# A change to a kernel

A Trainium2 kernel in raw Bass. Each change is traced through the code before it is run; then its result is given, and at the end why.

## The inputs

From the reference program:

~~~python
kernel_name = 'mk_early_fusion_d2_tok_img512_r4_1bf166'
~~~

The reference program's inputs, by name, type and shape:

~~~text
x: float32 [32, 3, 96, 96]
txt: float32 [32, 77, 128]
L0_tok_W_main: float32 [64, 768]
L0_tok_b_main: float32 [64]
L0_tok_W_sx: float32 [16, 768]
L0_tok_b_sx: float32 [16]
L0_tok_W_sy: float32 [16, 768]
L0_tok_b_sy: float32 [16]
L0_tok_ln_g: float32 [128]
L0_tok_ln_b: float32 [128]
L0_attn_qkv1_w: float32 [128, 384]
L0_attn_qkv2_w: float32 [128, 384]
L0_attn_proj_w: float32 [128, 128]
L0_attn_conv1_w: float32 [16, 6]
L0_attn_conv1_b: float32 [16]
L0_attn_conv2_w: float32 [4, 16]
L0_attn_conv2_b: float32 [4]
L0_attn_chain_logit: float32 []
L0_ffn_Wg: float32 [128, 8]
L0_ffn_W1: float32 [8, 128, 256]
L0_ffn_b1: float32 [8, 256]
L0_ffn_W2: float32 [8, 256, 128]
L0_ffn_b2: float32 [8, 128]
L1_attn_Wq: float32 [128, 128]
L1_attn_bq: float32 [128]
L1_attn_Wk: float32 [128, 128]
L1_attn_bk: float32 [128]
L1_attn_Wv: float32 [128, 128]
L1_attn_bv: float32 [128]
L1_attn_Wo: float32 [128, 128]
L1_attn_bo: float32 [128]
L1_attn_rel_k: float32 [137, 16]
L1_attn_rel_v: float32 [137, 16]
L1_ffn_router_w: float32 [128, 8]
L1_ffn_router_b: float32 [8]
L1_ffn_Wi: float32 [8, 128, 512]
L1_ffn_Wh: float32 [8, 128, 512]
L1_ffn_b: float32 [8, 512]
L1_ffn_Wo: float32 [8, 128, 128]
L1_ffn_bo: float32 [8, 128]
~~~

## The kernel

This version passes the check below. Parts that the changes do not touch are left out, as marked.

~~~python
from contextlib import ExitStack, contextmanager
import numpy as np
import concourse.bass as bass
from concourse import mybir
F32 = mybir.dt.float32
F16 = mybir.dt.float16
ALU = mybir.AluOpType
ACT = mybir.ActivationFunctionType
AX_X = mybir.AxisListType.X
B = 32
NT = 36
TX = 77
N = NT + TX
D = 128
H = 8
DK = D // H
# ... lines 17 to 20 left out
    def __init__(self, engine, sem, loop=0, per=0):
        self.engine, self.sem, self.base, self.per, self.n = engine, sem, loop * per, per, 0
# ... lines 23 to 141 left out
def norm_and_turn(nc, name, h, hT, ps, ident, eps, hn=None):
    with Phase(nc, name) as ph:
# ... lines 144 to 148 left out
        with ph.block() as block:
# ... lines 150 to 164 left out
            def _(act):
                act.wait_ge(var_ready, 1)
                act.activation(t["std"][:], t["var"][:], ACT.Sqrt, bias=eps[0:N]).then_inc(std_ready, 1)
                for k in range(B // 4):
                    act.wait_ge(turned, k + 1)
                    act.activation(hT[:, 4 * k:4 * k + 4, :], ps[:, k, 0:4 * N].rearrange("p (b n) -> p b n", n=N),
                                   ACT.Copy).then_inc(moved, 1)
# ... lines 172 to 175 left out
def after(engine, sem, count):
    if count > 0:
        engine.wait_ge(sem, count)
def logic_attention(nc, h, hT, ps, ident, dram):
# ... lines 180 to 184 left out
    PV, FIRST = N + DK, 6
    CA, CB, GA, X, Y = 0, 2, 4, 6, 7
    SCORED = (1, 3, 4, 6)
    maps = nc.dram_tensor("la_maps", (SAVED, N, C, W), F32, kind="Internal").ap()
    with Phase(nc, "la") as ph:
# ... lines 190 to 195 left out
        b1, b2, w_chain = sb("b1", [128, 1]), sb("b2", [128, 1]), sb("w_chain", [N, 1])
# ... lines 197 to 200 left out
        P, PT = sb("P", [N, 2, 2, H, PV]), sb("PT", [N, 2, W])
        S, ST = sb("S", [N, 4, 2, W]), sb("ST", [N, 2, W])
# ... lines 203 to 208 left out
        T, ych, yT = sb("T", [N, D]), sb("ych", [128, 4, N]), sb("yT", [128, N])
        top, total, inv = sb("top", [N, 2, H]), sb("total", [N, 2 * H]), sb("inv", [N, 2 * H])
        mix_top, mix_total, mix_inv = sb("mix_top", [N, H]), sb("mix_total", [N, H]), sb("mix_inv", [N, H])
        names = ("consts_in zeroed act_setup dve_setup qk_made qk_ready S_made half_made S_out ST_out top_ready shifted "
                 "conv_made hid_ready gate_made opened_ready PT_made PT1_out PT2_out V_made V_ready prod_made tail_made ln_ready tail_logged "
                 "T_ready chain_made ych_step ych_ready ET_made ET_ready base_made y_step yT_ready out_made added "
# ... lines 215 to 226 left out
        def ok(b):
            return 0 <= b < B
# ... lines 229 to 232 left out
        def banks(bank, parts=N):
# ... lines 234 to 238 left out
        def scored():
            return ps[0:N, X:X + 2, 0:HALF].rearrange("p k (s m) -> p k s m", s=4)
# ... lines 241 to 244 left out
        with ph.block() as block:
            @block.sync
            def _(sp):
                for tile, name in loads:
                    sp.dma_start(tile[:], dram[name]).then_inc(s["consts_in"], 16)
                sp.dma_start(w_chain[:], dram["la_chain"].partition_broadcast(N)).then_inc(s["consts_in"], 16)
# ... lines 251 to 269 left out
                        for hf in range(2):
                            x = slice(hf * HALF, (hf + 1) * HALF)
                            if g < G:
                                sp.dma_start(gate[g:G * R:G, :, x], opened[hf:128:2, pair % 2, i, :])\
                                  .then_inc(gates_in[pair % 2], 16)
                            else:
                                sp.dma_start(gate[G * R:N, :, x], opened[hf:8:2, pair % 2, i, :])\
                                  .then_inc(gates_in[pair % 2], 16)
                for p in range(-3, B):
                    n, f, z = p + 1, p + 2, p + 3
                    if ok(n):
                        sp.wait_ge(S_saved[n % 2], 64 * (n // 2 + 1))
                        sp.wait_ge(ln_saved[n % 2], 64 * (n // 2 + 1))
                        maps_in(n, 0)
                        last_row_in(n)
                        for g in range(1, 4):
                            maps_in(n, g)
                    if ok(p):
                        gates_out(p, 0)
                    if ok(n):
                        maps_in(n, 4)
                        maps_in(n, 5)
                    if ok(p):
                        gates_out(p, 1)
                    if ok(z):
                        sp.wait_ge(s["ST_out"], 2 * z + 2)
                        save(z, 2, ST[:], S_saved)
                    if ok(n):
                        maps_in(n, 6)
                    if ok(p):
                        gates_out(p, 2)
                    if ok(z):
                        sp.wait_ge(s["S_out"], 2 * z + 2)
                        save(z, 0, S[:, z % 4], S_saved)
                    if ok(p):
                        gates_out(p, 3)
                    if ok(f):
                        sp.wait_ge(s["ln_ready"], 2 * f + 1)
                        save(f, 4, Cr[:, f % 3:f % 3 + 1], ln_saved)
                        sp.wait_ge(s["ln_ready"], 2 * f + 2)
                        sp.wait_ge(s["tail_logged"], f + 1)
                        save(f, 5, Cl[:].unsqueeze(1), ln_saved)
            @block.gpsimd
            def _(pool):
                pool.memset(pairs[:], 0.0).then_inc(s["zeroed"], 1)
                pool.memset(left[:], 0.0).then_inc(s["zeroed"], 1)
                for p in PERIODS:
                    m, c, f, z = p - 1, p, p + 2, p + 3
                    if ok(f):
                        pool.wait_ge(s["inv_ready"], f + 1)
                        for i in range(2):
                            x = P[:, f % 2, i, :, 0:N]
                            pool.tensor_tensor(x, x, per_head(inv[:, i * H:(i + 1) * H]), ALU.mult).then_inc(s["P_ready"], 1)
                    if ok(c):
                        after(pool, s["soft_ready"], c)
                        pool.tensor_tensor(diff[:], S[:, c % 4, 1], S[:, c % 4, 0], ALU.subtract).then_inc(s["diff_ready"], 1)
                    if ok(m):
                        pool.wait_ge(s["mix_step"], 5 * m + 3)
                        pool.tensor_tensor(soft[:], soft[:], Cr[:, m % 3], ALU.add).then_inc(s["two_terms"], 1)
                    if ok(z):
                        for i in range(2):
                            pool.wait_ge(s["top_ready"], 2 * z + i + 1)
                            if i == 0:
                                after(pool, s["tail_made"], z - 1)
                            pool.tensor_tensor(P[:, z % 2, i, :, 0:N], by_head(S[:, z % 4, i]), per_head(top[:, i]),
                                               ALU.subtract).then_inc(s["shifted"], 1)
                    if ok(m):
                        pool.wait_ge(s["E_inv"], m + 1)
                        x = by_head(mix[:, m % 2])
                        pool.tensor_tensor(x, x, per_head(mix_inv[:]), ALU.mult).then_inc(s["E_ready"], 1)
            @block.tensor
            def _(pe):
                def conv(c, g):
                    slot = (G * c + g) % RING
                    if g == G:
                        pe.wait_ge(left_in[c % 2], 16 * (c // 2 + 1))
                    else:
                        pe.wait_ge(ring[slot], 16 * ((G * c + g) // RING + 1))
                    for i in range(4 if g < G else 1):
                        u = 2 * g + i // 2
# ... lines 350 to 356 stand in the diff
                        for hf in range(2):
                            x = slice(hf * HALF, (hf + 1) * HALF)
                            mm = pe.matmul(ps[64 * hf:64 * hf + 64, CA + i, 0:HALF], w1[rows].rearrange("p r o -> p (r o)"),
                                           left[:, c % 2, x] if g == G else pairs[rows, slot, x], start=True, stop=True)
                        if i % 2 or g == G:
                            mm.then_inc(s["conv_made"], 1)
                def gates(c, g):
                    if g % 2 == 0:
                        after(pe, s["opened_ready"], PAIRS * c + g // 2)
                    if g == 0:
                        after(pe, s["ET_ready"], c - 2)
                        after(pe, s["qk_ready"], min(c + 4, B))
                    pe.wait_ge(s["hid_ready"], UNITS * c + (2 * g + 2 if g < G else UNITS))
                    for i in range(4 if g < G else 1):
                        mm = pe.matmul(ps[32 * i:32 * i + 32, GA + g % 2, 0:HALF], w2[:].rearrange("p r c k -> p (r c k)"),
                                       hid[:, (2 * g + i // 2) % 4, i % 2, :], start=True, stop=True)
                    mm.then_inc(s["gate_made"], 1)
                def score(z, i, part):
                    if part == 0:
                        if i == 0:
                            pe.wait_ge(s["qk_ready"], z + 1)
                            after(pe, s["ych_ready"], z - 1)
                            after(pe, s["added"], z - 5)
                        elif i < 3:
                            pe.wait_ge(s["ST_out"], 2 * z + i)
                        else:
                            pe.wait_ge(s["S_out"], 2 * z + 1)
                    else:
                        pe.wait_ge(s["half_made"], 4 * z + i + 1)
                    for t in range(2):
                        for bank in range(2):
                            j = 2 * part + bank
                            rows = slice(32 * j, 32 * j + 32)
                            sides = k[rows, col(t)], q[rows, i % 2, col(t)]
                            mm = pe.matmul(ps[0:N, X + bank, col(2 * t + part)], *(sides if i < 2 else sides[::-1]),
                                           start=True, stop=True)
                    mm.then_inc(s["S_made"] if part else s["half_made"], 1)
# ... lines 394 to 400 stand in the diff
                def values(f):
                    pe.wait_ge(s["S_out"], 2 * min(f + 2, B))
                    pe.matmul(ps[0:N, X, 0:2 * D], hT[:, f, :], w_v[:], start=True, stop=True).then_inc(s["V_made"], 1)
                def right_product(f):
                    pe.wait_ge(s["PT1_out"], f + 1)
                    for hd in range(H):
                        mm = pe.matmul(ps[0:N, CB + hd // HB, col(hd % HB)], PT[:, 0, col(hd)], P[:, f % 2, 1, hd, 0:N],
                                       start=True, stop=True)
                    mm.then_inc(s["prod_made"], 1)
                def left_product(f):
                    pe.wait_ge(s["PT2_out"], f + 1)
                    pe.wait_ge(s["V_ready"], f + 1)
                    for hd in range(H):
                        bank, at = (CA + hd // 3, hd % 3) if hd < FIRST else (X, hd - FIRST)
                        mm = pe.matmul(ps[0:N, bank, at * PV:(at + 1) * PV], PT[:, 1, col(hd)], P[:, f % 2, 0, hd, :],
                                       start=True, stop=True)
                        if hd == FIRST - 1:
                            mm.then_inc(s["prod_made"], 1)
                    mm.then_inc(s["tail_made"], 1)
                def turn_mix(e):
                    pe.wait_ge(s["E_ready"], e + 1)
                    after(pe, s["opened_ready"], PAIRS * min(e + 3, B))
                    after(pe, s["qk_ready"], min(e + 6, B))
                    for hd in range(H):
                        tr = pe.transpose(ps[0:N, GA + hd // HB, col(hd % HB)], mix[:, e % 2, col(hd)], ident[0:N, 0:N])
                    tr.then_inc(s["ET_made"], 1)
                def attend(bank, values_of, weights):
                    for t in range(2):
                        for j in range(4):
                            mm = pe.matmul(ps[32 * j:32 * j + 32, bank, col(t)], values_of[:, 32 * j:32 * j + 32],
                                           weights[:, col(2 * j + t)], start=True, stop=True)
                    return mm
                def chain(b):
                    pe.wait_ge(s["T_ready"], 2 * b + 2)
                    attend(X, T[:], PT[:, 0]).then_inc(s["chain_made"], 1)
                def base(e):
                    pe.wait_ge(s["ET_ready"], e + 1)
                    after(pe, s["added"], e)
                    after(pe, s["S_out"], 2 * min(e + 6, B))
                    attend(Y, V1[:, e % 5], ET[:]).then_inc(s["base_made"], 1)
                def project(b):
                    after(pe, s["ET_ready"], b - 5)
                    after(pe, s["opened_ready"], PAIRS * min(b - 3, B))
                    for side, w in enumerate((w_n, w_m)):
                        for t in range(2):
                            mm = pe.matmul(ps[:, GA, col(2 * side + t)], w[:, t, :], hT[:, b, :], start=True, stop=True)
                    mm.then_inc(s["qk_made"], 1)
                def output(e):
                    pe.wait_ge(s["yT_ready"], e + 1)
                    pe.matmul(ps[0:N, Y, 256:256 + D], yT[:], w_out[:], start=True, stop=True).then_inc(s["out_made"], 1)
                pe.wait_ge(s["consts_in"], ALL_IN)
                pe.wait_ge(s["dve_setup"], 6)
                for p in PERIODS:
                    e, f = p - 2, p + 2
                    for g in range(STEPS):
                        if ok(p):
                            conv(p, g)
                        if g == 0 and ok(p + 1):
                            chain(p + 1)
                        if ok(p) and g:
                            gates(p, g - 1)
# ... lines 462 to 472 stand in the diff
                    if ok(e):
                        turn_mix(e)
                    if ok(f):
                        left_product(f)
                    if ok(e):
                        base(e)
                    if ok(p + 4):
                        project(p + 4)
                    if ok(e):
                        output(e)
            @block.scalar
            def _(act):
                def units(c, u):
                    act.wait_ge(s["conv_made"], UNITS * c + u + 1)
                    if u >= 4:
                        act.wait_ge(s["gate_made"], STEPS * c + (u - 4) // 2 + 1)
                    else:
                        after(act, s["gate_made"], STEPS * c - (1 if u < 2 else 0))
                    bank, n = (CA, CB)[u % 2], 2 if u < 2 * G else 1
                    act.activation(hid[:, u % 4, 0:n], ps[:, bank:bank + n, 0:HALF], ACT.Gelu_apprx_tanh, bias=b1[:])\
                       .then_inc(s["hid_ready"], 1)
                def open_gates(c, pair):
                    act.wait_ge(s["gate_made"], STEPS * c + 2 * pair + 2)
                    after(act, gates_in[pair % 2], 64 * ((PAIRS * c + pair) // 2))
                    act.activation(opened[:, pair % 2], ps[:, GA:GA + 2, 0:HALF], ACT.Tanh, bias=b2[:], scale=0.5)\
                       .then_inc(s["opened_ready"], 1)
                def turned_scores(z, i):
                    act.wait_ge(s["S_made"], 4 * z + i + 1)
                    if i == 0 and z >= 1:
                        act.wait_ge(S_saved[(z - 1) % 2], 64 * ((z - 1) // 2 + 1))
                    act.activation(as_scored(ST[:, i]), scored(), ACT.Copy).then_inc(s["ST_out"], 1)
                def turned_softmax(f):
                    act.wait_ge(s["PT_made"], 2 * f + 1)
                    after(act, s["chain_made"], f)
                    act.activation(two(PT[:, 0]), banks(CB), ACT.Copy).then_inc(s["PT1_out"], 1)
                def raise_mix(m):
                    act.wait_ge(s["mixed"], m + 1)
                    act.activation(mix[:, m % 2], mix[:, m % 2], ACT.Exp, scale=0.5).then_inc(s["E_raised"], 1)
                def raise_scores(z):
                    act.wait_ge(s["shifted"], 2 * z + 2)
                    x = P[:, z % 2].rearrange("p i h n -> p (i h) n")[:, :, 0:N]
                    act.activation(x, x, ACT.Exp).then_inc(s["P_raised"], 1)
                def raise_difference(c):
                    act.wait_ge(s["abs_ready"], c + 1)
                    act.activation(soft[:], soft[:], ACT.Exp, scale=-1.0).then_inc(s["abs_raised"], 1)
                def softplus(c):
                    act.wait_ge(s["abs_raised"], c + 1)
                    act.activation(soft[:], soft[:], ACT.Ln, bias=one[0:N]).then_inc(s["soft_logged"], 1)
                def log_right(f):
# ... lines 522 to 542 stand in the diff
                for p in PERIODS:
                    m, f, z = p - 1, p + 2, p + 3
                    for u in range(UNITS):
                        if ok(p):
                            units(p, u)
                            if u in (5, 9, 13):
                                open_gates(p, (u - 5) // 4)
                        if ok(z) and u in (3, 7):
                            turned_scores(z, u // 7)
                    if ok(p):
                        open_gates(p, 3)
                    if ok(f):
                        turned_softmax(f)
                    act.preload_act_table_set("natural_log_exp_and_others")
                    if ok(m):
                        raise_mix(m)
                    if ok(z):
                        raise_scores(z)
                    if ok(p):
# ... lines 562 to 571 stand in the diff
                def sums(f):
                    dve.wait_ge(s["P_raised"], f + 1)
                    signal(dve, dve.tensor_reduce(total[:], P[:, f % 2].rearrange("p i h n -> p (i h) n")[:, :, 0:N], AX_X, ALU.add),
                           s["sum_step"], f + 1)
                    after(dve, s["P_ready"], 2 * f)
                    dve.reciprocal(inv[:], total[:]).then_inc(s["inv_ready"], 1)
                def chained(b):
                    dve.wait_ge(s["chain_made"], b + 1)
                    y = ych[:, b % 4]
                    signal(dve, dve.tensor_scalar(y, ps[:, X, col(0)], half_mask[:, 0:1], None, ALU.mult), s["ych_step"], b + 1)
                    dve.scalar_tensor_tensor(y, ps[:, X, col(1)], half_mask[:, 1:2], y, ALU.mult, ALU.add).then_inc(s["ych_ready"], 1)
                def softplus(m):
                    dve.wait_ge(s["soft_logged"], m + 1)
                    dve.wait_ge(s["diff_ready"], m + 1)
                    dve.scalar_tensor_tensor(soft[:], diff[:], 0.0, soft[:], ALU.max, ALU.add).then_inc(s["soft_ready"], 1)
                def straight_scores(z, i):
                    dve.wait_ge(s["S_made"], 4 * z + i + 3)
                    x = S[:, z % 4, i]
                    if i == 0:
                        after(dve, s["mix_step"], 5 * (z - 3))
                    signal(dve, dve.tensor_copy(as_scored(x), scored()), s["S_out"], 2 * z + i + 1)
                    if i == 0:
                        after(dve, s["shifted"], 2 * z)
                    dve.tensor_reduce(top[:, i], by_head(x), AX_X, ALU.max).then_inc(s["top_ready"], 1)
                def mixing(m, i):
                    A = mix[:, m % 2]
                    S1, S2, chain = S[:, m % 4, 0], S[:, m % 4, 1], Cr[:, m % 3]
                    if i == 1:
                        for j in range(2):
                            dve.wait_ge(gates_in[j], 128 * (m + 1))
                        after(dve, s["ET_made"], m - 1)
                        done = dve.scalar_tensor_tensor(A, gate[:, 2], -0.5, gate[:, 0], ALU.mult, ALU.add)
                    elif i == 2:
                        dve.wait_ge(s["soft_ready"], m + 1)
                        done = dve.scalar_tensor_tensor(soft[:], gate[:, 1], 1.0, soft[:], ALU.add, ALU.mult)
                    elif i == 3:
                        done = dve.scalar_tensor_tensor(chain, gate[:, 3], 1.0, chain, ALU.add, ALU.mult)
                    elif i == 4:
                        dve.wait_ge(s["mix_step"], 5 * m + 3)
                        done = dve.scalar_tensor_tensor(A, A, 0.5, S2, ALU.add, ALU.mult)
                    elif i == 5:
                        dve.wait_ge(s["mix_step"], 5 * m + 4)
                        done = dve.scalar_tensor_tensor(A, S1, 2.0, A, ALU.mult, ALU.add)
                    done.then_inc(s["mix_step"], 1)
                    if i == 3:
                        dve.wait_ge(s["mix_step"], 5 * m + 3)
                        dve.sem_inc(s["gates_used"], 1)
                def mix_sum(m):
                    A = mix[:, m % 2]
                    dve.wait_ge(s["two_terms"], m + 1)
                    dve.wait_ge(s["mix_step"], 5 * m + 5)
                    signal(dve, dve.tensor_tensor(A, A, soft[:], ALU.add), s["mix_top_step"], 2 * m + 1)
                    dve.tensor_reduce(mix_top[:], by_head(A), AX_X, ALU.max).then_inc(s["mix_top_step"], 1)
                def mix_shift(m):
                    A = by_head(mix[:, m % 2])
                    dve.wait_ge(s["mix_top_step"], 2 * m + 2)
                    dve.tensor_tensor(A, A, per_head(mix_top[:]), ALU.subtract).then_inc(s["mixed"], 1)
                def absolute(c):
                    dve.wait_ge(s["diff_ready"], c + 1)
                    dve.scalar_tensor_tensor(soft[:], diff[:], -1.0, diff[:], ALU.mult, ALU.max).then_inc(s["abs_ready"], 1)
                def turned_softmax(f):
                    dve.wait_ge(s["PT_made"], 2 * f + 2)
                    after(dve, s["chain_made"], f)
                    dve.tensor_copy(two(PT[:, 1]), banks(CA)).then_inc(s["PT2_out"], 1)
                def values(f):
                    dve.wait_ge(s["V_made"], f + 1)
                    dve.tensor_copy(V1[:, f % 5], ps[0:N, X, 0:D])
                    after(dve, s["tail_made"], f - 1)
                    dve.tensor_copy(P[:, f % 2, 0, :, N:PV], ps[0:N, X, D:2 * D].rearrange("p (h d) -> p h d", d=DK)).then_inc(s["V_ready"], 1)
                def mix_total_of(m):
                    dve.wait_ge(s["E_raised"], m + 1)
                    signal(dve, dve.tensor_reduce(mix_total[:], by_head(mix[:, m % 2]), AX_X, ALU.add), s["E_step"], m + 1)
                    after(dve, s["E_ready"], m)
                    dve.reciprocal(mix_inv[:], mix_total[:]).then_inc(s["E_inv"], 1)
                def turned_mix(e):
# ... lines 647 to 652 stand in the diff
                    dve.wait_ge(s["ych_ready"], e + 1)
                    signal(dve, dve.scalar_tensor_tensor(yT[:], ps[:, Y, col(0)], half_mask[:, 0:1], ych[:, e % 4], ALU.mult, ALU.add),
                           s["y_step"], e + 1)
                    dve.scalar_tensor_tensor(yT[:], ps[:, Y, col(1)], half_mask[:, 1:2], yT[:], ALU.mult, ALU.add).then_inc(s["yT_ready"], 1)
                def projected(b):
                    dve.wait_ge(s["qk_made"], b + 1)
                    after(dve, s["S_made"], 4 * b)
                    for i in range(2):
                        dve.tensor_scalar(q[:, i], ps[:, GA, 0:2 * N], which[:, i:i + 1], None, ALU.mult)
                    dve.tensor_copy(k[:], ps[:, GA, 2 * N:4 * N]).then_inc(s["qk_ready"], 1)
                def add_output(e):
                    dve.wait_ge(s["out_made"], e + 1)
                    dve.tensor_tensor(h[:, e, :], ps[0:N, Y, 256:256 + D], h[:, e, :], ALU.add).then_inc(s["added"], 1)
                def setup(i, instruction):
                    signal(dve, instruction, s["dve_setup"], i)
                setup(1, dve.memset(one[:], 1.0))
                setup(2, dve.memset(tiny[:], 1e-6))
                dve.wait_ge(s["consts_in"], ALL_IN)
                setup(3, dve.tensor_tensor(w1[:], key_hot[:].unsqueeze(2).broadcast_to([128, 4, 16]),
                                           w1_rows[:].unsqueeze(1).broadcast_to([128, 4, 16]), ALU.mult))
                setup(4, dve.tensor_tensor(w2[:], g_hot[:].rearrange("p (r k) -> p r k", k=2).unsqueeze(2).broadcast_to([128, 4, 4, 2]),
                                           w2_rows[:].unsqueeze(1).unsqueeze(3).broadcast_to([128, 4, 4, 2]), ALU.mult))
                setup(5, dve.tensor_scalar(b2[:], b2[:], 0.5, None, ALU.mult))
                dve.wait_ge(s["act_setup"], 1)
                setup(6, dve.tensor_scalar(w_chain[:], w_chain[:], 0.5, 0.5, ALU.mult, ALU.add))
                for p in PERIODS:
                    m, c, e, f, z = p - 1, p, p - 2, p + 2, p + 3
                    if ok(f):
                        sums(f)
                    if ok(p + 1):
                        chained(p + 1)
                    if ok(m):
                        softplus(m)
                        for i in range(1, 6):
                            mixing(m, i)
                    if ok(z):
                        straight_scores(z, 0)
                    if ok(m):
                        mix_sum(m)
                        mix_shift(m)
                    if ok(z):
                        straight_scores(z, 1)
                    if ok(c):
                        absolute(c)
                    if ok(f):
                        turned_softmax(f)
                        values(f)
                    if ok(m):
# ... lines 701 to 706 stand in the diff
                        projected(p + 4)
                    if ok(e):
                        add_output(e)
def expert_choice(nc, h, hT, ps, ident, eps, dram):
    E, F, TOP, PLACES = 8, 256, 2 * N // 8, 32
    HALF, Q = B // 2, 4
    GROUPS = HALF // Q
    with Phase(nc, "ec") as ph:
        sb = ph.sb
        hn = sb("hn", [N, B, D])
        w_gate = sb("w_gate", [D, E])
        w1, b1 = sb("w1", [D, E, F]), sb("b1", [128, E, 2])
        w2, b2 = sb("w2", [128, E, 2, D]), sb("b2", [128, E, D])
        place_no = sb("place_no", [N, PLACES])
        consts_in = ph.sem("consts_in")
        with ph.block() as block:
            @block.sync
            def _(sp):
                sp.dma_start(w_gate[:], dram["ec_w_gate"]).then_inc(consts_in, 16)
                sp.dma_start(place_no[:], dram["ec_place_no"].partition_broadcast(N)).then_inc(consts_in, 16)
                sp.dma_start(b1[:], dram["ec_b1"]).then_inc(consts_in, 16)
                sp.dma_start(w1[:], dram["ec_w1"]).then_inc(consts_in, 16)
                sp.dma_start(w2[:], dram["ec_w2"]).then_inc(consts_in, 16)
                sp.dma_start(b2[:].rearrange("p e d -> p (e d)"), dram["ec_b2"].partition_broadcast(128)).then_inc(consts_in, 16)
        norm_and_turn(nc, "ec_norm", h, hT, ps, ident, eps, hn)
        gate, place = sb("gate", [N, B, E]), sb("place", [N, B, E])
        peak, total, inv = sb("peak", [N, B]), sb("total", [N, B]), sb("inv", [N, B])
        rows = sb("rows", [128, 2, N])
        left, best = sb("left", [128, 2, N]), sb("best", [128, 2, 4, 8])
        above, equal, rank = sb("above", [128, 2, N]), sb("equal", [128, 2, N]), sb("rank", [128, 2, N])
        room, ones = sb("room", [128, 2]), sb("ones", [128, N])
        hot, weighted = sb("hot", [N, 2, E, Q, PLACES]), sb("weighted", [N, 2, E, Q, PLACES])
        chosen_x = sb("chosen_x", [D, 2, E, HALF, PLACES])
        back = sb("back", [128, 2 * GROUPS, E, N])
        hid = sb("hid", [128, 2, 2, HALF, PLACES])
        result = sb("result", [128, 2 * GROUPS, E, D])
        names = ("scores_made shifted raised gate_ready rows_made chosen turned_back place_ready hot_ready weighted_ready "
                 "gathered chosen_x_ready turned back_ready hid_zero hid_made hid_ready out_made out_ready put_back added dve_step").split()
        s = {n: ph.sem(n) for n in names}
        wide = [N, B, E]
        def images(q):
            return slice(Q * q, Q * q + Q)
        with ph.block() as block:
            @block.tensor
            def _(pe):
                def gather(q):
                    pe.wait_ge(s["hot_ready"], q + 1)
                    after(pe, s["chosen_x_ready"], q)
                    for i in range(Q):
                        mm = pe.matmul(ps[:, i // 2, i % 2 * 256:(i % 2 + 1) * 256], hn[:, Q * q + i, :], hot[:, q % 2, :, i, :],
                                       start=True, stop=True)
                    mm.then_inc(s["gathered"], 1)
                def turn(q):
                    pe.wait_ge(s["weighted_ready"], q + 1)
                    after(pe, s["back_ready"], q)
                    for e in range(E):
                        tr = pe.transpose(ps[:, 2 + e // HB, e % HB * N:(e % HB + 1) * N],
                                          weighted[:, q % 2, e].rearrange("p i s -> p (i s)"), ident[0:N, 0:N])
                    tr.then_inc(s["turned"], 1)
                def first(n):
                    k, e = n // E, n % E
                    if e == 0:
                        pe.wait_ge(s["chosen_x_ready"], GROUPS * (k + 1))
                    for c in range(2):
                        after(pe, s["hid_ready"], 2 * n - 1 + c)
                        pe.matmul(ps[:, 4 + c, 0:HALF * TOP], w1[:, e, c * 128:(c + 1) * 128], chosen_x[:, k, e, :, 0:TOP],
                                  start=True, stop=True).then_inc(s["hid_made"], 1)
                def second(n):
                    pe.wait_ge(s["hid_ready"], 2 * n + 2)
                    after(pe, s["out_ready"], n - 1)
                    for g in range(GROUPS):
                        for c in range(2):
                            mm = pe.matmul(ps[:, 6 + n % 2, g * D:(g + 1) * D], hid[:, n % 2, c, images(g)].rearrange("p i s -> p (i s)"),
                                           w2[:, n % E, c, :], start=(c == 0), stop=(c == 1))
                    mm.then_inc(s["out_made"], 1)
                def put_back(q):
                    k = q // GROUPS
                    bank = 4 if q in (5, 7) else 0
                    pe.wait_ge(s["out_ready"], E * (k + 1))
                    pe.wait_ge(s["back_ready"], 2 * GROUPS)
# ... lines 787 to 823 left out
            def _(act):
                def take_chosen(q):
                    act.wait_ge(s["gathered"], q + 1)
                    act.activation(chosen_x[:, q // GROUPS, :, images(q % GROUPS), :].rearrange("p e i s -> p i e s"),
                                   ps[:, 0:2, :].rearrange("p k (i e s) -> p (k i) e s", e=E, s=PLACES), ACT.Copy)\
# ... lines 829 to 920 left out
def relative_attention(nc, h, hT, ps, ident, dram):
# ... lines 922 to 929 left out
    with Phase(nc, "ra") as ph:
# ... lines 931 to 943 left out
        Y2_AT, SEL_AT = (N + 1) * DK, (N + 1) * DK + 16 * H * B
# ... lines 945 to 963 left out
        with ph.block() as block:
# ... lines 965 to 983 left out
            def _(pe):
# ... lines 985 to 1025 left out
                def far_values(v):
                    if v >= 4:
                        pe.wait_ge(s["y2_dve"] if v % 2 else s["y2_act"], (v - 4) // 2 + 1)
                    for g in range(2 * v, min(2 * v + 2, G4)):
                        for r in range(4):
                            at = 4 * g + r
                            if at < N:
                                mm = pe.matmul(ps[32 * r:32 * r + 32, v % 4, g % 2 * 256:(g % 2 + 1) * 256], rel_v[:, at * DK:at * DK + 32],
                                               weights[:].rearrange("k h b n -> k (h b) n")[:, :, at], start=True, stop=True)
                    mm.then_inc(s["y2_made"], 1)
                def place(c):
# ... lines 1037 to 1042 left out
                    for hd in range(H):
                        for r in range(4):
                            n = len(range(4 * lo + r, min(4 * hi, N), 4))
                            mm = pe.matmul(ps[:, 4 + r, 0:n * B], pick[32 * r:32 * r + DK, hd, :],
                                           y2[32 * r:32 * r + DK, 0:n, hd * B:(hd + 1) * B], start=(hd == 0), stop=(hd == H - 1))
# ... lines 1048 to 1110 left out
            def _(act):
                act.wait_ge(s["consts_in"], ALL_IN)
                act.wait_ge(s["bias_set"], 1)
                for c in range(B // Q4):
                    act.wait_ge(s["q_made"], c + 1)
                    for t in range(2):
                        a = act.activation(q[:, t, Q4 * c:Q4 * c + Q4, :].rearrange("p b n -> p (b n)"), ps[:, 3 * (c % 2), 0:Q4 * N],
                                           ACT.Identity, bias=q_bias[:, t:t + 1], scale=q_scale[:, t:t + 1])
                    a.then_inc(s["q_ready"], 1)
                for u in range(CHUNKS):
                    act.wait_ge(s["far_made"], u + 1)
                    act.activation(*far_out(u, 0), ACT.Copy).then_inc(s["far_act"], 1)
                for b in range(B + 2):
# ... lines 1124 to 1126 left out
                    if b >= 2:
                        act.wait_ge(s["turned"], b - 1)
                        bank = 4 + 2 * (b % 2)
                        act.activation(weights[:, :, b - 2, :].rearrange("k (c h) n -> k c h n", c=2),
                                       ps[0:N, bank:bank + 2, 0:HB * N].rearrange("p c (h n) -> p c h n", h=HB),
                                       ACT.Copy).then_inc(s["weights_ready"], 1)
                for v in range(0, 15, 2):
                    if v == 8:
                        act.wait_ge(s["pick_made"], 1)
                        for r in range(2):
                            a = act.activation(*placed(0, r), ACT.Copy)
                        a.then_inc(s["pick_act"], 1)
                    act.wait_ge(s["y2_made"], v + 1)
                    act.activation(*far_values_out(v), ACT.Copy).then_inc(s["y2_act"], 1)
                act.wait_ge(s["pick_made"], 2)
                for r in range(2):
                    a = act.activation(*placed(1, r), ACT.Copy)
# ... lines 1144 to 1211 left out
def lstm_experts(nc, h, hT, ps, ident, eps, dram, out):
    E, K, T = 8, 2, B
# ... lines 1214 to 1217 left out
    m_dram = nc.dram_tensor("ls_masks", (T * E * K, NP), F16, kind="Internal").ap()
    w_dram = nc.dram_tensor("ls_weights", (T * E * K, N), F32, kind="Internal").ap()
    halves = (slice(0, N - 1), slice(N - 1, N))
    with Phase(nc, "ls") as ph:
# ... lines 1222 to 1231 left out
        logit, pick = sb("logit", [N, T, E]), sb("pick", [N, T, E])
        best, late = sb("best", [N, K, T]), sb("late", [N, T])
        ratio, weight = sb("ratio", [N, T]), sb("weight", [N, K, T])
        mask, wmask = sb("mask", [N, T, E, K]), sb("wmask", [N, T, E, K])
# ... lines 1236 to 1241 left out
        hT_parts = sb("hT_parts", [D, T, 2, NP], F16)
# ... lines 1243 to 1255 left out
        wide = [N, T, E]
        with ph.block() as block:
            @block.sync
            def _(sp):
# ... lines 1260 to 1293 left out
                for t in range(2, T):
                    if t + 1 < T:
# ... lines 1296 to 1298 left out
                result(T - 2)
                result(T - 1)
                sp.wait_ge(s["rows_out"], 32 * T)
            @block.tensor
            def _(pe):
# ... lines 1304 to 1311 left out
                for b in range(T):
# ... lines 1313 to 1322 left out
                for t in range(T):
# ... lines 1324 to 1348 left out
                outputs(T - 1)
            @block.scalar
            def _(act):
                def turn(i, dst):
                    act.wait_ge(s["turned_made"], i + 1)
                    act.activation(dst, ps[:, i, 0:4 * N].rearrange("p (k n) -> p k n", k=4), ACT.Copy).then_inc(s["turned_ready"], 1)
# ... lines 1355 to 1364 left out
                def high_part(q):
                    act.wait_ge(s["state_ready"], q + 1)
                    act.activation(state_parts[:, 0, q % P * 2:q % P * 2 + 2].rearrange("p e c -> p (e c)"), state[:],
                                   ACT.Copy).then_inc(s["high_ready"], 1)
                by_part = hT_parts[:].rearrange("p t i n -> p i t n")
                act.activation(by_part[:, 0, :, 0:N], hT[:], ACT.Copy).then_inc(s["hT_high"], 1)
                act.wait_ge(w_in_loaded, 16)
                act.activation(w_in_parts[:, 0], w_in[:], ACT.Copy).then_inc(s["w_in_high"], 1)
                act.wait_ge(w_rec_loaded, 16)
                act.activation(w_rec_parts[:, 0], w_rec[:], ACT.Copy).then_inc(s["w_rec_high"], 1)
# ... lines 1375 to 1380 left out
                for q in range(P * T):
# ... lines 1382 to 1395 left out
                cell_tanh(P * T - 1)
                high_part(P * T - 1)
            @block.vector
            def _(dve):
# ... lines 1400 to 1454 left out
                steps.done(dve.tensor_tensor(logit[:], ps[0:N, 6, 0:T * E].rearrange("p (t e) -> p t e", e=E),
# ... lines 1456 to 1486 left out
                for q in range(P * T):
                    if q:
                        new_state(q - 1)
                    if q // P + 1 < T:
# ... lines 1491 to 1498 left out
                q = P * T - 1
# ... lines 1500 to 1503 left out
                add_outputs(T - 1)
# ... lines 1505 to 1512 left out
        ps = ctx.enter_context(nc.psum_tensor("ps", [128, 8, BANK], F32))
# ... lines 1514 to 1531 left out
def host_layout(a):
# ... lines 1533 to 1561 left out
    stack = lambda *w: np.stack([m.reshape(D, 2, 4, DK) for m in w], axis=3).reshape(D, 2, 128)
# ... lines 1563 to 1566 left out
    which = row % 32 // DK
    P["la_which"] = np.stack([which == i for i in range(2)], 1) * np.float32(DK ** -0.5)
    r4, c8 = row % 32 // 8, row % 8
    P["la_key_hot"] = (r4[:, None] == np.arange(4)).astype(np.float32)
    P["la_w1_rows"] = np.where(c8[:, None] < 6, a["L0_attn_conv1_w"].T[c8 % 6], 0).astype(np.float32)
    P["la_g_hot"] = (row[:, None] // 16 == np.arange(8).reshape(2, 4).T.reshape(-1)).astype(np.float32)
    P["la_w2_rows"] = a["L0_attn_conv2_w"].T[row % 16]
# ... lines 1574 to 1588 left out
    P["ra_rel_k"] = np.tile(a["L1_attn_rel_k"][place].T, (H, 1))
    k = np.arange(N)
    P["ra_rel_v"] = np.zeros((N, N + 1, DK), np.float32)
    P["ra_rel_v"][:, :N] = a["L1_attn_rel_v"][np.clip(k[:, None] - k[None, :], -far, far) + far]
    P["ra_rel_v"] = P["ra_rel_v"].reshape(N, (N + 1) * DK)
    odd = np.arange(D) // DK % 2
# ... lines 1595 to 1597 left out
    for hd in range(H):
        pick[:, np.arange(DK), hd, hd * DK + np.arange(DK)] = 1.0
# ... lines 1600 to 1619 left out
~~~

## The check

Each version is built for the chip and then run in the instruction-level simulator with its race detector on. The run must end, and the outputs must be finite and agree with the reference within bounds. A version can fail by a data race, a semaphore race, a deadlock, NaN or inf, wrong values, a read of memory that it has not written, or a refusal by the build. The simulator fills memory that was never written with NaN and refuses most reads of bytes that still belong to an earlier tile. The race detector takes semaphore waits and drains, with what follows from them, as order. Queue order serves between TensorE's matmuls and transposes, except in the row-tile case below; on another engine it does not order a compute instruction's write after an earlier compute instruction's read, whatever the distance. It also counts as data races, when nothing orders them, two engines on one PSUM bank and 32-partition quadrant, reads included; two matmuls from different row tiles of one tiling mode into one bank and quadrant; and two Pool instructions in which different Q7 cores both read or both write the same 16 partitions, the cores being counted from each operand's start partition. A wait on an engine's compute instruction covers its earlier compute instructions. Most reads of SBUF or PSUM bytes last written under another tensor's name are refused, padding included.

## Change 1, to the kernel above

~~~diff
--- before.py
+++ after.py
@@ -350,7 +350,6 @@
                         if i == 0 and g == 0:
                             after(pe, s["hid_ready"], UNITS * c)
                             pe.wait_ge(s["ln_ready"], 2 * min(c + 2, B))
-                            pe.wait_ge(s["T_ready"], 2 * min(c + 2, B) - 1)
                         elif i % 2 == 0 and g:
                             pe.wait_ge(s["hid_ready"], UNITS * c + u - 1)
                         rows = slice(32 * i, 32 * i + 32)
@@ -394,7 +393,6 @@
                 def turn_softmax(f, i):
                     pe.wait_ge(s["P_ready"], 2 * f + i + 1)
                     after(pe, s["ln_ready"], 2 * f)
-                    after(pe, s["T_ready"], 2 * f)
                     for hd in range(H):
                         tr = pe.transpose(ps[0:N, (CB, CA)[i] + hd // HB, col(hd % HB)], P[:, f % 2, i, hd, 0:N], ident[0:N, 0:N])
                     tr.then_inc(s["PT_made"], 1)
@@ -462,11 +460,10 @@
                         if ok(p + 3) and g in SCORED:
                             score(p + 3, SCORED.index(g), 0)
                             score(p + 3, SCORED.index(g), 1)
-                    if ok(f):
-                        turn_softmax(f, 0)
                     if ok(p):
                         gates(p, 7)
                     if ok(f):
+                        turn_softmax(f, 0)
                         turn_softmax(f, 1)
                         values(f)
                         right_product(f)
@@ -522,21 +519,16 @@
                     act.wait_ge(s["prod_made"], 2 * f + 1)
                     act.activation(two(Cr[:, f % 3]), banks(CB), ACT.Ln, bias=tiny[0:N]).then_inc(s["ln_ready"], 1)
                 def log_left(f):
-                    act.wait_ge(s["prod_made"], 2 * f + 2)
+                    act.wait_ge(s["T_ready"], 2 * f + 1)
                     if f >= 1:
                         act.wait_ge(ln_saved[(f - 1) % 2], 64 * ((f - 1) // 2 + 1))
                     x = ps[0:N, CA:CA + 2, 0:3 * PV].rearrange("p k (h n) -> p k h n", n=PV)
                     act.activation(Cl[:, 0:FIRST * N].rearrange("p (k h n) -> p k h n", k=2, n=N), x[:, :, :, 0:N],
                                    ACT.Ln, bias=tiny[0:N]).then_inc(s["ln_ready"], 1)
-                    after(act, s["chain_made"], f)
-                    act.activation(T[:, 0:FIRST * DK].rearrange("p (k h d) -> p k h d", k=2, d=DK), x[:, :, :, N:PV],
-                                   ACT.Copy, scale=w_chain[:]).then_inc(s["T_ready"], 1)
-                    act.wait_ge(s["tail_made"], f + 1)
+                    act.wait_ge(s["T_ready"], 2 * f + 2)
                     x = ps[0:N, X, 0:2 * PV].rearrange("p (h n) -> p h n", n=PV)
                     act.activation(Cl[:, FIRST * N:W].rearrange("p (h n) -> p h n", n=N), x[:, :, 0:N],
                                    ACT.Ln, bias=tiny[0:N]).then_inc(s["tail_logged"], 1)
-                    act.activation(T[:, FIRST * DK:D].rearrange("p (h d) -> p h d", d=DK), x[:, :, N:PV],
-                                   ACT.Copy, scale=w_chain[:]).then_inc(s["T_ready"], 1)
                 act.wait_ge(s["consts_in"], ALL_IN)
                 signal(act, act.activation(w_chain[:], w_chain[:], ACT.Tanh, scale=0.5), s["act_setup"], 1)
                 act.wait_ge(s["dve_setup"], 6)
@@ -562,10 +554,10 @@
                         raise_difference(p)
                     if ok(f):
                         log_right(f)
+                    if ok(f):
+                        log_left(f)
                     if ok(p):
                         softplus(p)
-                    if ok(f):
-                        log_left(f)
                     act.preload_act_table_set("gelu_apprx_tanh_and_others")
             @block.vector
             def _(dve):
@@ -647,6 +639,16 @@
                     dve.wait_ge(s["ET_made"], e + 1)
                     after(dve, s["base_made"], e)
                     dve.tensor_copy(two(ET[:]), banks(GA)).then_inc(s["ET_ready"], 1)
+                def transported(f):
+                    dve.wait_ge(s["prod_made"], 2 * f + 2)
+                    after(dve, s["chain_made"], f)
+                    dve.tensor_scalar(T[:, 0:FIRST * DK].rearrange("p (k h d) -> p k h d", k=2, d=DK),
+                                      ps[0:N, CA:CA + 2, 0:3 * PV].rearrange("p k (h n) -> p k h n", n=PV)[:, :, :, N:PV],
+                                      w_chain[:], None, ALU.mult).then_inc(s["T_ready"], 1)
+                    dve.wait_ge(s["tail_made"], f + 1)
+                    dve.tensor_scalar(T[:, FIRST * DK:D].rearrange("p (h d) -> p h d", d=DK),
+                                      ps[0:N, X, 0:2 * PV].rearrange("p (h n) -> p h n", n=PV)[:, :, N:PV],
+                                      w_chain[:], None, ALU.mult).then_inc(s["T_ready"], 1)
                 def attended(e):
                     dve.wait_ge(s["base_made"], e + 1)
                     after(dve, s["out_made"], e)
@@ -701,6 +703,8 @@
                         mix_total_of(m)
                     if ok(e):
                         turned_mix(e)
+                    if ok(f):
+                        transported(f)
                     if ok(e):
                         attended(e)
                     if ok(p + 4):
~~~

### Trace

1. The diff, hunk by hunk.
 - `conv`: drops the wait `T_ready >= 2*min(c+2,B)-1`; `ln_ready` stays. Banks CA/CB (0 to 3).
 - `turn_softmax`: drops `after(pe, T_ready, 2f)`. Banks CB/CA.
 - Tensor period loop: `turn_softmax(f, 0)` moves after `gates(p, 7)`.
 - `log_left` on ScalarE: waits on `T_ready` instead of `prod_made`, `chain_made` and `tail_made`; both writes of `T` go. Banks CA, CA+1 and X (6).
 - Scalar period loop: `log_left(f)` moves before `softplus(p)`.
 - New `transported(f)` on VectorE: two `tensor_scalar` writes of `T`, each raising `T_ready`.
 - Vector period loop: `transported(f)` stands between `turned_mix(e)` and `attended(e)`.

2. `conv`. The first matmuls of period c write CA, where the T columns and log columns of f = c+1 were read. The remaining wait is `ln_ready >= 2*min(c+2,B)`. For c = 0 that is 4, reached by `log_left(1)`. That activation now waits for `T_ready >= 2*1+1 = 3`, the first `transported(1)` instruction. So `ln_ready` 4 implies that VectorE's read of CA is done. For c = 31 the value is 64, from `log_left(31)`, with `T_ready` 63 behind it. The dropped wait is covered.

3. `turn_softmax(f, i)`. Its destination is CB for i = 0 and CA for i = 1. `after(pe, ln_ready, 2*f)` remains; for f = 1 it is 2, from `log_left(0)`, behind `T_ready` 1. CA is free of both readers. The removed value 2f also stood for the tail in bank X, but this function does not write X; the X writers are taken in step 7.

4. The move of `turn_softmax(f, 0)`. ScalarE's `open_gates(p, 3)` needs `gate_made` from `gates(p, 7)`, and ScalarE's `turned_softmax(f)` comes after it, so issuing the transposes later closes no cycle. `gates(p, 7)` waits on the last `hid_ready` of the period, which also frees CB from the Gelu reads. No fault here.

5. `transported(f)` itself. The operands are a PSUM read, a `[N,1]` fp32 scalar and an SBUF fp32 output, with one PSUM tensor input, which VectorE may take. `w_chain` was last written by setup 6 on VectorE, through `signal`, before the loop. The first instruction waits for `prod_made >= 2f+2` (the FIRST-1 matmul of `left_product(f)`), the second for `tail_made >= f+1`. `T` is overwritten after `chain_made >= f`, that is after `chain(f-1)` read it. The two parts cover columns 0 to 95 and 96 to 127, so all 128 columns have a writer. The value `x * w_chain` is the old `ACT.Copy` with a scale. All `T_ready` increments now come from one engine.

6. Does the new placement deadlock? In period p, VectorE reaches `transported(f)` after `mix_total_of(m)` and `turned_mix(e)`. It needs `left_product(f)`, which needs `PT2_out` and `V_ready`, both issued earlier on VectorE, and follows `turn_mix(e)`. It also needs `chain(p+1)`, issued at g = 0 of the same period. ScalarE waits in `log_left(f)` for `T_ready`, while VectorE's earlier need from it is `E_raised` from `raise_mix(m)`, already issued. TensorE's next items, `base(e)` and `project(p+4)`, do not wait for the log. No cycle appears.

7. Bank X, the tail. `left_product(f)` writes heads 6 and 7 to `ps[0:N, X, 0:2*PV]`, PV = 113+16 = 129, so columns 0 to 257. There are now two readers:
 - VectorE's second `tensor_scalar`, raising `T_ready` to 2f+2;
 - ScalarE's tail Ln, after `act.wait_ge(s["T_ready"], 2 * f + 2)`, raising `tail_logged`.
 The two readers are ordered one after the other. Who writes X next? `chain(b)`, with `pe.wait_ge(s["T_ready"], 2 * b + 2)` and then `attend(X, T[:], PT[:, 0])`, writing partitions 0 to 127 of bank X, `col(0)` and `col(1)`.

8. Question: does `T_ready >= 2b+2` still cover the tail Ln of f = b? In the old code the tail Ln stood before the second `T` copy on ScalarE, and that copy raised `T_ready`; a wait on it covered the earlier Ln. Now the increment is VectorE's, and the Ln itself waits for that same value. Take f = 0 in period p = -2. VectorE raises `T_ready` to 2. This releases ScalarE's tail Ln of bank X and, in period -1 at g = 0, `chain(0)` on TensorE. Both start from the same increment.

9. Does any other wait place `chain(b)` after `tail_logged >= b+1`? For p = -1, `conv` is not issued, since `ok(-1)` is false. Between `left_product(0)` and `chain(0)` TensorE has at most `project(2)`, since e = -4; it waits on nothing of the tail. For a middle period, p = 10, b = 11: `conv(10, 0)` waits on `ring` or `hid_ready` 10*UNITS, from period 9 before `log_left(11)`, and on `ln_ready >= 24`. That 24 is the first Ln of `log_left(11)`, which precedes the tail Ln on ScalarE, so it says nothing of the tail. The ring load for image 10 sits behind `ln_saved` of image 10, and so `tail_logged` 11, not 12. `base(9-2)` and `output(7)` wait on VectorE values, and VectorE waits on no ScalarE instruction after this tail Ln. The only printed waiter on `tail_logged` is the sync queue in `save(f, 5, ...)`. The last trip, b = 31 in p = 30, has the same shape. Nothing orders the two.

10. Consequence. TensorE writes bank X, all quadrants, while ScalarE may read partitions 0 to 112 of columns 0 to 257 there. The byte ranges overlap as well. The Trainium skill's PSUM page says that two engines on one bank and quadrant at once raise `PSUM_COLLISION`, and asks for a guard by bank and quadrant.

11. The rest, briefly. VectorE's read of CA+1 beside ScalarE's `log_right` on CB uses different banks. VectorE's `attended` reads Y (7) while ScalarE may read X (6): different banks. `Cl` is still saved after `ln_ready` and `tail_logged`.

12. Forecast. The removed `T_ready` waits on CA close through `ln_ready`, and no deadlock shows. The unordered pair is the tail Ln on bank X against `chain(b)`, present from b = 0 and for every image, with no path between them. That should be reported as a data race before any comparison of values.

Verdict before the run: it fails with a data race (chance of passing: 4 in 100).

### Result

The version failed with a data race.

~~~text
PsumBankConflict: PSUM bank conflict (core 0): PE WRITE(ps) and the earlier Activation READ(ps) both use PSUM bank 6, partitions 0-31, and nothing orders them: the earlier instruction is Activation instruction #24 and engine PE is only synchronized with Activation instructions through #20.
Prior Instruction I-10487 : ACT Activation wait:S[la_T_ready]>=2 out=[dt.float32@la_Cl_set+678:[[904, 113], [1, 226]]] in=[dt.float32@ps_set+3072:[[4096, 113], [129, 2], [1, 113]], dt.float32@la_tiny_set:[[1, 113], [1, 1]], 1, 0] func=ActivationFunctionType.Ln  update:S[la_tail_logged]++1
Current Instruction I-2742 :  PE Matmult wait:S[la_T_ready]>=2 out=[dt.float32@ps_set+3072:[[4096, 32], [1, 113]]] in=[dt.float32@la_PT_set:[[1808, 113], [1, 113]], dt.float32@la_T_set:[[128, 113], [1, 32]]] start_tensor_calc=True stop_tensor_calc=True tile_size=(128, 32) tile_position=(0, 0) 
~~~

## Trying a fix

Step 8 found this fault: the prior instruction is the tail Ln raising `la_tail_logged`, the current one the first matmul of `chain(0)`; both wait for `la_T_ready` >= 2 on bank 6, X. `chain(b)` itself needs `tail_logged >= b + 1`, since later X writers follow it.

~~~diff
--- before.py
+++ after.py
@@ -431,4 +431,5 @@
                 def chain(b):
                     pe.wait_ge(s["T_ready"], 2 * b + 2)
+                    pe.wait_ge(s["tail_logged"], b + 1)
                     attend(X, T[:], PT[:, 0]).then_inc(s["chain_made"], 1)
                 def base(e):
~~~

The count b + 1 is reached by the tail Ln of image b, one period earlier, so every `chain(b)` follows that read. `T_ready` stays for VectorE's writes of `T`. The Ln needs only that period's `tail_made` and older saves, so no cycle closes. `score` follows through `ych_ready`, and `values` and `left_product` by queue order. A second fault behind the first is the remaining risk, and it looks small. Chance of passing: 90 in 100.

The patched version passed the check.

The clean pass confirms the cause, and the patch cures the fault, though no chip run was made. It gives up `chain(b)` starting beside the tail Ln; the change otherwise stays. The forecast's "needs only that period's `tail_made` and older saves" is false: the Ln waits for `T_ready` 2f + 2, so also for VectorE's `transported(f)` and `chain_made` f. No printed place needs another repair; the moved hunks were not tested singly.

## Why change 1 failed

Two engines may not use one PSUM bank and quadrant at once, reads included; the check states this rule and the Trainium skill's PSUM page gives it for the chip.

In the passing kernel the tail Ln stood on ScalarE before the copy that raised `T_ready`, so the wait covered both. On a chip an overlap raises `PSUM_COLLISION` and spoils the read; the columns also overlap, so the log could read overwritten data.

The trace in hindsight. The trace's forecast was right, and steps 8 and 9 decided it.

Step 9 is false at "VectorE waits on no ScalarE instruction after this tail Ln". In period p, `absolute(p)` feeds `raise_difference(p)` and `softplus(p)`, and the latter now stands after `log_left(f)`; VectorE's `softplus(m)` waits on its `soft_logged` in period p+1. TensorE's `chain(p+2)` is issued at g = 0 of that period and waits on none of that, so the finding stands. Step 10 gives the Ln too many columns: by the message's `[129, 2], [1, 113]` it reads columns 0 to 112 and 129 to 241, which still overlap the write.

The patched version's pass bears out steps 2, 3 and 6 for the checker: with the dropped `T_ready` waits and the new order it reports no other race and no deadlock.

To carry over. When a read of a PSUM bank stays on one engine while the increment that announced the bank free moves to another, check that each later access by another engine to that bank and quadrant is ordered after the read, by a wait on it or by what follows from other waits; a wait for a value that the read also waits for does not give that order.
